# A change to a kernel

A Trainium2 kernel in Tile for eight cores. Each change is traced through the code before it is run; then its result is given, and at the end why.

## The inputs

From the reference program:

~~~python
kernel_name = 'mk_seq_preln_d1_jaxref_r8_d3fe8d'
~~~

The reference program's inputs, by name, type and shape, before any split over the cores:

~~~text
L0_attn_x: bfloat16 [2, 2048, 128]
L0_attn_Wq: bfloat16 [128, 128]
L0_attn_bq: bfloat16 [128]
L0_attn_Wk: bfloat16 [128, 128]
L0_attn_bk: bfloat16 [128]
L0_attn_Wv: bfloat16 [128, 1024]
L0_attn_bv: bfloat16 [1024]
L0_attn_gamma: bfloat16 [128]
L0_attn_beta: bfloat16 [128]
L0_ffn_Wg: bfloat16 [128, 8]
L0_ffn_bg: bfloat16 [8]
L0_ffn_W0: bfloat16 [8, 128, 512]
L0_ffn_b0: bfloat16 [8, 512]
L0_ffn_W1: bfloat16 [8, 128, 512]
L0_ffn_b1: bfloat16 [8, 512]
L0_ffn_W2: bfloat16 [8, 512, 128]
L0_ffn_b2: bfloat16 [8, 128]
~~~

## The kernel

This version passes the check below.

~~~python
import numpy as np
import concourse.bass as bass
import concourse.tile as tile
from concourse import mybir
from concourse.masks import make_identity
F32 = mybir.dt.float32
BF16 = mybir.dt.bfloat16
F16 = mybir.dt.float16
U32 = mybir.dt.uint32
AF = mybir.ActivationFunctionType
OP = mybir.AluOpType
AX = mybir.AxisListType
EPS = 1e-5
SHIFT = 7.0
def input_shard_spec():
    hp = ("core_b", "hbm")
    return {
        "L0_attn_x": ("core_a", None, None),
        "L0_attn_Wq": (None, hp),
        "L0_attn_bq": (hp,),
        "L0_attn_Wk": (None, hp),
        "L0_attn_bk": (hp,),
        "L0_attn_Wv": (None, hp),
        "L0_attn_bv": (hp,),
    }
def kernel(tc, ins, outs):
    nc = tc.nc
    x = ins["L0_attn_x"]
    out = outs[0]
    pe, dve, act, pool, sp = nc.tensor, nc.vector, nc.scalar, nc.gpsimd, nc.sync
    import contextlib
    with contextlib.ExitStack() as st:
        cst = st.enter_context(tc.sbuf_pool(name="cst", bufs=1))
        wrk = st.enter_context(tc.sbuf_pool(name="wrk", bufs=2))
        ppool = st.enter_context(tc.sbuf_pool(name="pp", bufs=6))
        psS = st.enter_context(tc.psum_pool(name="psS", bufs=2))
        psP = st.enter_context(tc.psum_pool(name="psP", bufs=1))
        xt = cst.tile([128, 16, 128], BF16, name="xt")
        xsrc = x[0].rearrange("(p n) d -> p n d", n=16)
        wk = cst.tile([128, 32], BF16, name="wk")
        wq = cst.tile([128, 32], BF16, name="wq")
        wv = cst.tile([128, 256], BF16, name="wv")
        gba = cst.tile([128, 1], BF16, name="gba")
        gbb = cst.tile([128, 1], BF16, name="gbb")
        bqr = cst.tile([1, 32], BF16, name="bqr")
        bvr = cst.tile([1, 256], BF16, name="bvr")
        xr = cst.tile([128, 2, 2, 128], BF16, name="xr")
        sp.dma_start(out=xt[:, 0:4, :], in_=xsrc[:, 0:4, :])
        sp.dma_start(out=gba[:], in_=ins["L0_attn_gamma"][:].rearrange("(p o) -> p o", o=1))
        sp.dma_start(out=wk[:], in_=ins["L0_attn_Wk"][:, :])
        sp.dma_start(out=wq[:], in_=ins["L0_attn_Wq"][:, :])
        sp.dma_start(out=xt[:, 4:8, :], in_=xsrc[:, 4:8, :])
        sp.dma_start(out=gbb[:], in_=ins["L0_attn_beta"][:].rearrange("(p o) -> p o", o=1))
        sp.dma_start(out=bqr[:], in_=ins["L0_attn_bq"][:].rearrange("(o c) -> o c", o=1))
        sp.dma_start(out=wv[:], in_=ins["L0_attn_Wv"][:, :])
        sp.dma_start(out=xt[:, 8:12, :], in_=xsrc[:, 8:12, :])
        sp.dma_start(out=xt[:, 12:16, :], in_=xsrc[:, 12:16, :])
        sp.dma_start(out=bvr[:], in_=ins["L0_attn_bv"][:].rearrange("(o c) -> o c", o=1))
        pid = sp.partition_id()
        xrows = x[0][bass.ds((pid % 4) * 512, 512), :]
        w1s = cst.tile([128, 8, 512], BF16, name="w1s")
        w0s = cst.tile([128, 8, 512], BF16, name="w0s")
        w2s = cst.tile([128, 8, 4, 128], BF16, name="w2s")
        w1b = cst.tile([128, 8, 512], BF16, name="w1b")
        w0b = cst.tile([128, 8, 512], BF16, name="w0b")
        W0, W1, W2 = ins["L0_ffn_W0"], ins["L0_ffn_W1"], ins["L0_ffn_W2"]
        wg = cst.tile([128, 8], BF16, name="wg")
        wgb = cst.tile([128, 8], BF16, name="wgb")
        b2 = cst.tile([8, 128], BF16, name="b2")
        for k in range(2):
            es = slice(4 * k, 4 * k + 4)
            for ws, wb, W in ((w1s, w1b, W1), (w0s, w0b, W0)):
                sp.dma_start(out=ws[0:127, es], in_=W[es, 0:127, :].rearrange("e d h -> d e h"))
                sp.dma_start(out=wb[0:127, es], in_=W[es, 127:128, :].rearrange("e o h -> o e h").broadcast_to([127, 4, 512]))
            if k == 0:
                sp.dma_start(out=w1s[127:128, :, :], in_=ins["L0_ffn_b1"][:, :].unsqueeze(0))
                sp.dma_start(out=w0s[127:128, :, :], in_=ins["L0_ffn_b0"][:, :].unsqueeze(0))
                sp.dma_start(out=xr[:], in_=xrows.rearrange("(h p u) d -> p h u d", h=2, u=2))
                sp.dma_start(out=wg[0:127], in_=ins["L0_ffn_Wg"][0:127, :])
                dve.memset(wgb[:], 0.0)
                sp.dma_start(out=wgb[0:127], in_=ins["L0_ffn_Wg"][127:128, :].broadcast_to([127, 8]))
                sp.dma_start(out=wg[127:128], in_=ins["L0_ffn_bg"][:].unsqueeze(0))
                sp.dma_start(out=b2[:], in_=ins["L0_ffn_b2"][:, :])
        for k in range(2):
            es = slice(4 * k, 4 * k + 4)
            sp.dma_start(out=w2s[:, es], in_=W2[es, :, :].rearrange("e (j p) d -> p e j d", p=128))
        scr = cst.tile([128, 1], F32, name="scr")
        zz = cst.tile([128, 512], BF16, name="zz")
        idb = cst.tile([128, 128], BF16, name="idb")
        idf = cst.tile([128, 128], F32, name="idf")
        amat = cst.tile([128, 128], F32, name="amat")
        gw = cst.tile([128, 128], F32, name="gw")
        wvf = cst.tile([128, 32], F32, name="wvf")
        gv = cst.tile([128, 32], F32, name="gv")
        bvs = cst.tile([1, 32], F32, name="bvs")
        ones1 = cst.tile([1, 128], F32, name="ones1")
        oneb = cst.tile([1, 1], BF16, name="oneb")
        mhalf = cst.tile([128, 8], F32, name="mhalf")
        ebase = cst.tile([128, 1], F32, name="ebase")
        mone = cst.tile([128, 1], F32, name="mone")
        vall = cst.tile([128, 16, 2, 17], F16, name="vall")
        iota = cst.tile([128, 8], F32, name="iota")
        kT = cst.tile([128, 2048], BF16, name="kT")
        qT = [cst.tile([128, 2048], BF16, name=f"qT{h}") for h in range(2)]
        xff = [cst.tile([128, 128], F32, name=f"xff{u}") for u in range(4)]
        ET = mybir.EngineType
        st.enter_context(tc.manual_schedule(engines={ET.PE, ET.Activation, ET.DVE, ET.Pool}))
        dve.memset(idb[:], 0.0)
        pool.affine_select(out=idb[:], in_=idb[:], compare_op=OP.not_equal, fill=1.0, base=0, pattern=[[-1, 128]], channel_multiplier=1)
        dve.memset(scr[:], 1.0)
        act.activation(scr[:], scr[:], AF.Exp)
        dve.memset(zz[:], 0.0)
        def warm(n, tag):
            wm = psP.tile([128, 512], F32, name="wm", tag=tag)
            for _ in range(n):
                pe.matmul(wm[:], zz[:, 0:128], zz[:], start=True, stop=True)
        warm(2, "y")
        warm(2, "h")
        dve.memset(gw[:, 32:96], 0.0)
        dve.tensor_copy(idf[:], idb[:])
        dve.tensor_scalar(amat[:], idf[:], 1.0 / 128.0, None, OP.subtract)
        KPAD = float(np.array([0x3F803F80], dtype=np.uint32).view(np.float32)[0])
        assert -4.0 * SHIFT / 32.0 == -0.875
        QPAD = float(np.array([0xBF60BF60], dtype=np.uint32).view(np.float32)[0])
        def pad(t, c0, c1, v):
            pool.memset(t[96:128, c0 * 512 : c1 * 512].bitcast(F32), v)
        pad(kT, 0, 1, KPAD)
        pad(qT[0], 0, 1, QPAD)
        pool.memset(oneb[:], 1.0)
        pool.memset(mhalf[:], -0.5)
        pool.memset(vall[:], 1.0)
        pool.memset(mone[:], -1.0)
        pool.memset(ones1[:], 1.0)
        pool.memset(ebase[:], 2.718281828459045)
        pad(qT[0], 1, 2, QPAD)
        pad(kT, 1, 4, KPAD)
        for e in range(8):
            pool.memset(iota[:, e : e + 1], float(e))
        for u in range(4):
            pool.memset(xff[u][:, 127:128], 1.0)
        gbf = cst.tile([128, 2], F32, name="gbf")
        wh = cst.tile([128, 3, 96], BF16, name="wh")
        wvh = cst.tile([128, 32], BF16, name="wvh")
        wvl = cst.tile([128, 32], BF16, name="wvl")
        wr3 = cst.tile([128, 2, 96], BF16, name="wr3")
        bq3 = cst.tile([1, 2, 96], BF16, name="bq3")
        wl = cst.tile([128, 3, 96], BF16, name="wl")
        qb = cst.tile([128, 2], F32, name="qb")
        bvb = cst.tile([128, 32], F32, name="bvb")
        xrb = cst.tile([128, 2, 2, 128], F32, name="xrb")
        xT = cst.tile([128, 2048], BF16, name="xT")
        Rb = cst.tile([96, 2048], F32, name="Rb")
        stt_ = cst.tile([128, 16, 6], F32, name="bnst")
        mv = cst.tile([128, 16, 2], F32, name="mv")
        vv = cst.tile([128, 16], F32, name="vv")
        rr = cst.tile([128, 16], F32, name="rr")
        wps = {}
        def prep_w1():
            dve.tensor_copy(gbf[:, 0:1], gba[:])
            dve.tensor_scalar(gw[:, 0:32], wk[:], gbf[:, 0:1], None, OP.mult)
            dve.tensor_scalar(gw[:, 32:128].rearrange("p (h c) -> p h c", c=48)[:, :, 0:16], wq[:].rearrange("p (h c) -> p h c", h=2), gbf[:, 0:1], None, OP.mult)
            wps["k"] = psP.tile([128, 128], F32, name="wps", tag="pv")
            pe.matmul(wps["k"][:, 0:96], amat[:], gw[:, 0:96], start=True, stop=True)
            rep = wps["k"][:, 0:96].rearrange("p (a c) -> p a c", a=3).unsqueeze(2).broadcast_to([128, 3, 3, 32])
            act.copy(wh[:].rearrange("p a (r c) -> p a r c", r=3), rep)
        def prep_w2():
            rep = wps["k"][:, 0:96].rearrange("p (a c) -> p a c", a=3).unsqueeze(2).broadcast_to([128, 3, 3, 32])
            dve.tensor_tensor(wl[:].rearrange("p a (r c) -> p a r c", r=3), rep, wh[:].rearrange("p a (r c) -> p a r c", r=3), OP.subtract)
        def prep_qb():
            pool.memset(wr3[:], 0.0)
            pool.memset(bq3[:], 0.0)
            for h in range(2):
                hs = slice(h * 16, h * 16 + 16)
                pool.tensor_copy(wr3[:, h].rearrange("p (r c) -> p r c", r=3)[:, :, hs], wq[:, hs].unsqueeze(1).broadcast_to([128, 3, 16]))
                pool.tensor_copy(bq3[:, h].rearrange("p (r c) -> p r c", r=3)[:, :, hs], bqr[:, hs].unsqueeze(1).broadcast_to([1, 3, 16]))
        def qb_mm():
            t = psP.tile([128, 2], F32, name="qbp", tag="pv")
            wps["q"] = t
            for h in range(2):
                pe.matmul(t[0:96, h : h + 1], wr3[:, h, :], gbb[:],
                          start=(h == 0), stop=False, skip_group_check=True)
                pe.matmul(t[0:96, h : h + 1], bq3[:, h, :], oneb[:],
                          start=False, stop=(h == 1), skip_group_check=True)
        def prep_qb2():
            dve.tensor_copy(qb[0:96, :], wps["q"][0:96, :])
        def prep_v():
            dve.tensor_copy(gbf[:, 1:2], gbb[:])
            dve.tensor_reduce(wvf[:], wv[:].rearrange("p (c k) -> p c k", k=8), AX.X, OP.add)
            dve.tensor_scalar(gv[:], wvf[:], gbf[:, 0:1], None, OP.mult)
            t = psP.tile([128, 32], F32, name="wvp", tag="pv")
            wps["v"] = t
            pe.matmul(t[:], amat[:], gv[:], start=True, stop=True)
        def prep_v2():
            t = wps["v"]
            dve.tensor_copy(wvh[:], t[:])
            dve.tensor_tensor(wvl[:], t[:], wvh[:], OP.subtract)
        def prep_bv():
            dve.tensor_reduce(bvs[:], bvr[:].rearrange("p (c k) -> p c k", k=8), AX.X, OP.add)
        def prep_bv2():
            t = psP.tile([128, 32], F32, name="bvp", tag="y")
            wps["b"] = t
            pe.matmul(t[:], gbf[:, 1:2].broadcast_to([128, 128]), wvf[:], start=True, stop=False)
            pe.matmul(t[:], ones1[:], bvs[:], start=False, stop=True)
        def prep_bv3():
            dve.tensor_copy(bvb[:], wps["b"][:])
            for h in range(2):
                dve.tensor_tensor(
                    xrb[:, h].rearrange("p u (a b) -> p (u a) b", b=16), xr[:, h].rearrange("p u (a b) -> p (u a) b", b=16),
                    bvb[:, h * 16 : h * 16 + 16].unsqueeze(1).broadcast_to([128, 16, 16]), OP.add)
        def stats(c, now=True):
            ns = range(4 * c, 4 * c + 4)
            cs = slice(4 * c, 4 * c + 4)
            for n in ns:
                dve.bn_stats(stt_[:, n, :], xt[:, n, :])
            for n in ns:
                dve.bn_aggr(mv[:, n, :], stt_[:, n, :])
            dve.tensor_scalar(vv[:, cs], mv[:, cs, 1], 1.0 + EPS, EPS * EPS, OP.mult, OP.add)
            if now:
                rpow(c)
        def rpow(c):
            cs = slice(4 * c, 4 * c + 4)
            pool.tensor_tensor(rr[:, cs], vv[:, cs], mhalf[:, 0:4], OP.pow)
        PT = {}
        def trans(c, eng, tag):
            th = psP.tile([128, 512], BF16, name="th", tag=tag)
            for k in range(4):
                pe.transpose(th[:, k * 128 : k * 128 + 128], xt[:, 4 * c + k, :], idb[:])
            eng(xT[:, c * 512 : c * 512 + 512], th[:])
        def rbc_mm(c, tag="h"):
            rp = psP.tile([128, 512], F32, name="rp", tag=tag)
            PT[("r", c)] = rp
            for k in range(4):
                n = 4 * c + k
                pe.transpose(rp[0:96, k * 128 : k * 128 + 128], rr[:, n : n + 1].broadcast_to([128, 96]), idf[:])
        def rbc_ev(c, eng):
            eng(Rb[:, c * 512 : c * 512 + 512], PT.pop(("r", c))[0:96, :])
        def rbc(c, eng):
            rbc_mm(c)
            rbc_ev(c, eng)
        def proj_mm(j, c, ps):
            sl = slice(c * 512, c * 512 + 512)
            pe.matmul(ps[0:96, :], wh[:, j, :], xT[:, sl], start=True, stop=False)
            pe.matmul(ps[0:96, :], wl[:, j, :], xT[:, sl], start=False, stop=True)
        def proj_tmp(c, ps):
            tmp = wrk.tile([96, 512], F32, name="ptmp", tag="ptmp", bufs=3)
            dve.tensor_tensor(tmp[:], ps[0:96, :], Rb[:, c * 512 : c * 512 + 512], OP.mult)
            return tmp
        def proj_hi(j, c, tmp, eng):
            sl = slice(c * 512, c * 512 + 512)
            if j == 0:
                (act.copy if eng is act else eng.tensor_copy)(kT[0:96, sl], tmp[:])
            elif eng is act:
                act.activation(qT[j - 1][0:96, sl], tmp[:], AF.Identity, bias=qb[0:96, j - 1 : j])
            else:
                eng.tensor_scalar(qT[j - 1][0:96, sl], tmp[:], qb[0:96, j - 1 : j], None, OP.add)
        def proj_lo(j, c, tmp, eng):
            sl = slice(c * 512, c * 512 + 512)
            if j == 0:
                eng.tensor_tensor(kT[64:96, sl], tmp[64:96, :], kT[64:96, sl], OP.subtract)
            else:
                dst = qT[j - 1][32:64, sl]
                eng.scalar_tensor_tensor(dst, tmp[32:64, :], qb[32:64, j - 1 : j], dst, OP.add, OP.subtract)
        def proj_a(j, c, tag):
            ps = psP.tile([128, 512], F32, name="pj", tag=tag)
            proj_mm(j, c, ps)
            PT[(j, c)] = proj_tmp(c, ps)
        def proj_b(j, c, hi, lo):
            tmp = PT.pop((j, c))
            proj_hi(j, c, tmp, hi)
            proj_lo(j, c, tmp, lo)
        def proj_all(j, c, tag, hi, lo):
            ps = psP.tile([128, 512], F32, name="pj", tag=tag)
            proj_mm(j, c, ps)
            tmp = proj_tmp(c, ps)
            proj_hi(j, c, tmp, hi)
            proj_lo(j, c, tmp, lo)
        def vproj(c, tag):
            vp = psP.tile([128, 8, 32], F32, name="vp", tag=tag)
            PT[("v", c)] = vp
            for k in range(8):
                n = 8 * c + k
                tsl = slice(n * 128, n * 128 + 128)
                pe.matmul(vp[:, k, :], xT[:, tsl], wvh[:], start=(k == 0), stop=False, skip_group_check=True)
                pe.matmul(vp[:, k, :], xT[:, tsl], wvl[:], start=False, stop=(k == 7), skip_group_check=True)
        def vproj_b(c):
            cs = slice(8 * c, 8 * c + 8)
            vp = PT.pop(("v", c))
            dve.tensor_tensor(vall[:, cs, :, 0:16], vp[:].rearrange("p k (h c) -> p k h c", h=2),
                              rr[:, cs].unsqueeze(2).unsqueeze(3).broadcast_to([128, 8, 2, 16]), OP.mult)
        wgf = cst.tile([128, 8], F32, name="wgf")
        b2f = cst.tile([8, 128], BF16, name="b2f")
        def prep_expert(e):
            for ws, wb in ((w1s, w1b), (w0s, w0b)):
                pool.tensor_tensor(ws[0:127, e, :], ws[0:127, e, :], wb[0:127, e, :], OP.subtract)
        def prep_gate():
            pool.tensor_tensor(wgf[:], wg[:], wgb[:], OP.subtract)
            pool.tensor_scalar(b2f[:], b2[:], 2.0, None, OP.mult)
        P_ = {}
        S_ = {}
        PV = {}
        ST = {}
        def qk(un, st, keep=0):
            hl, u = un // 2, un % 2
            s = psS.tile([128, 1024], F32, name="S", tag="S")
            if keep:
                pe.matmul(s[:, 0:keep], kT[:, 0:128], qT[0][:, 0:keep], start=True, stop=True)
            for k, (i, c) in enumerate(st):
                o = u * 1024 + c * 512
                pe.matmul(s[:, k * 512 : k * 512 + 512], kT[:, i * 128 : i * 128 + 128], qT[hl][:, o : o + 512], start=True, stop=True)
            S_[(un, tuple(st))] = s
        def ex(un, st):
            s = S_.pop((un, tuple(st)))
            p = ppool.tile([128, 1024], F16, name="p", tag="p")
            act.activation(p[:], s[:], AF.Exp, scale=0.25)
            P_[(un, tuple(st))] = p
        def pvs(un, st, stop=False):
            hl = un // 2
            first = un not in PV
            if first:
                PV[un] = psP.tile([128, 8, 17], F32, name="pvt", tag="pv")
            pv = PV[un]
            p = P_.pop((un, tuple(st)))
            for k, (i, c) in enumerate(st):
                for m in range(4):
                    pe.matmul(pv[:, c * 4 + m, :], p[:, k * 512 + m * 128 : k * 512 + m * 128 + 128], vall[:, i, hl, :],
                              start=(first and k == 0 and m == 0), stop=stop, skip_group_check=True)
        def pre_a(un):
            hl, u = un // 2, un % 2
            pv = PV.pop(un)
            rec = wrk.tile([128, 8], F32, name="rec")
            dve.reciprocal(rec[:], pv[:, :, 16])
            x1 = wrk.tile([128, 128], F32, name="x1")
            x1v = x1[:].rearrange("p (a b) -> p a b", a=8)
            dve.tensor_tensor(x1v, pv[:, :, 0:16], rec[:].unsqueeze(2).broadcast_to([128, 8, 16]), OP.mult)
            ST[un] = dict(x1=x1)
        def pre_a2(un):
            hl, u = un // 2, un % 2
            x1 = ST[un]["x1"]
            (pool if un in (1, 2) else dve).tensor_tensor(x1[:], x1[:], xrb[:, hl, u, :], OP.add)
        def pre_a3(un):
            x1 = ST[un]["x1"]
            bs = wrk.tile([128, 6], F32, name="bs")
            m2 = wrk.tile([128, 2], F32, name="m2")
            dve.bn_stats(bs[:], x1[:])
            dve.bn_aggr(m2[:], bs[:])
            ve = wrk.tile([128, 1], F32, name="ve")
            (pool if un in (1, 2) else dve).tensor_scalar(ve[:], m2[:, 1:2], EPS, None, OP.add)
            rs = wrk.tile([128, 1], F32, name="rs")
            pool.tensor_tensor(rs[:], ve[:], mhalf[:, 0:1], OP.pow)
            ST[un].update(m2=m2, rs=rs)
        def pre_b(un):
            d = ST[un]
            xn = xff[un]
            (pool if un in (1, 2) else dve).tensor_scalar(xn[:, 0:127], d["x1"][:, 0:127], d["m2"][:, 0:1], d["rs"][:], OP.subtract, OP.mult)
        def pre_c(un, tag="y"):
            d = ST[un]
            xn = xff[un]
            tp = psP.tile([128, 128], F32, name="tp", tag=tag)
            pe.transpose(tp[:], xn[:], idf[:])
            xTb = wrk.tile([128, 128], BF16, name="xTb")
            xTf = wrk.tile([128, 128], F32, name="xTf")
            dve.tensor_copy(xTb[:], tp[:])
            dve.tensor_copy(xTf[:], tp[:])
            d["xTb"], d["xTf"] = xTb, xTf
        def gate_a(un, tag="y"):
            d = ST[un]
            lg = psP.tile([128, 8], F32, name="lg", tag=tag)
            pe.matmul(lg[:], d["xTf"][:], wgf[:], start=True, stop=True)
            lgs = wrk.tile([128, 8], F32, name="lgs")
            dve.tensor_copy(lgs[:], lg[:])
            m8 = wrk.tile([128, 8], F32, name="m8")
            i8 = wrk.tile([128, 8], U32, name="i8")
            dve.max(m8[:], lgs[:])
            dve.max_index(i8[:], m8[:], lgs[:])
            d["m8"], d["i8"] = m8, i8
        def gate_b(un):
            d = ST[un]
            m8, i8 = d["m8"], d["i8"]
            df = wrk.tile([128, 1], F32, name="df")
            pool.tensor_tensor(df[:], m8[:, 1:2], m8[:, 0:1], OP.subtract)
            e_ = wrk.tile([128, 1], F32, name="ex")
            pool.tensor_tensor(e_[:], ebase[:], df[:], OP.pow)
            idx = wrk.tile([128, 2], F32, name="idx")
            pool.tensor_copy(idx[:], i8[:, 0:2])
            sm = wrk.tile([128, 1], F32, name="sm")
            pool.tensor_scalar(sm[:], e_[:], 1.0, 2.0 if un < 3 else 1.0, OP.add, OP.mult)
            w1 = wrk.tile([128, 1], F32, name="w1")
            pool.tensor_tensor(w1[:], sm[:], mone[:], OP.pow)
            w2 = wrk.tile([128, 1], F32, name="w2")
            pool.tensor_tensor(w2[:], w1[:], e_[:], OP.mult)
            c1 = wrk.tile([128, 8], F32, name="c1")
            cc = wrk.tile([128, 8], F32, name="cc")
            pool.tensor_scalar(c1[:], iota[:], idx[:, 0:1], w1[:], OP.is_equal, OP.mult)
            pool.tensor_scalar(cc[:], iota[:], idx[:, 1:2], w2[:], OP.is_equal, OP.mult)
            pool.tensor_tensor(cc[:], cc[:], c1[:], OP.add)
            ccb = wrk.tile([128, 8], BF16, name="ccb")
            pool.tensor_copy(ccb[:], cc[:])
            d["cc"], d["ccb"] = cc, ccb
        def gate_c(un, tag="y"):
            d = ST[un]
            ct = psP.tile([8, 128], BF16, name="ct", tag=tag)
            pe.transpose(ct[:], d["ccb"][:], idb[:])
            cts = wrk.tile([8, 128], BF16, name="cts")
            dve.tensor_copy(cts[:], ct[:])
            d["cts"] = cts
        def gate_d(un, tag="y"):
            d = ST[un]
            bp = psP.tile([128, 128], F32, name="bp", tag=tag)
            pe.matmul(bp[:], d["cts"][:], (b2f if un < 3 else b2)[:], start=True, stop=True)
            dve.tensor_tensor(d["x1"][:], d["x1"][:], bp[:], OP.add)
        def ffn_upg(un, e, big=False):
            d = ST[un]
            if big:
                gh = psS.tile([128, 1024], F32, name="S", tag="S")
                g, h = gh[:, 0:512], gh[:, 512:1024]
            else:
                g = psP.tile([128, 512], F32, name="g", tag="g")[:]
                h = psP.tile([128, 512], F32, name="h", tag="h")[:]
            d[("gh", e)] = (g, h)
            for j in range(4):
                pe.matmul(g[:, j * 128 : j * 128 + 128], w1s[:, e, j * 128 : j * 128 + 128], d["xTb"][:], start=(j == 0), stop=(j == 3), skip_group_check=True)
        def ffn_uph(un, e):
            d = ST[un]
            h = d[("gh", e)][1]
            for j in range(4):
                pe.matmul(h[:, j * 128 : j * 128 + 128], w0s[:, e, j * 128 : j * 128 + 128], d["xTb"][:], start=(j == 0), stop=(j == 3), skip_group_check=True)
        def ffn_nl(un, e):
            d = ST[un]
            g, h = d.pop(("gh", e))
            if un == 3:
                sl = wrk.tile([128, 512], BF16, name="sl")
                act.activation(sl[:], g, AF.Silu)
                if e % 2 == 1:
                    hc = wrk.tile([128, 512], BF16, name="hc")
                    act.copy(hc[:], h)
                    h = hc[:]
                d[("s", e)] = (sl, h)
            else:
                t = wrk.tile([128, 512], F32, name="t")
                act.activation(t[:], g, AF.Tanh, scale=0.5)
                s = wrk.tile([128, 512], F32, name="s")
                dve.scalar_tensor_tensor(s[:], t[:], 1.0, g, OP.add, OP.mult)
                d[("s", e)] = (s, h)
        def ffn_nl2(un, e):
            d = ST[un]
            s, h = d.pop(("s", e))
            uu = wrk.tile([128, 512], BF16, name="uu")
            dve.tensor_tensor(uu[:], s[:], h, OP.mult)
            d[("u", e)] = uu
        def ffn_down(un, e, tag="y"):
            d = ST[un]
            uu = d.pop(("u", e))
            y = psP.tile([128, 128], F32, name="yt", tag=tag)
            for j in range(4):
                pe.matmul(y[:], uu[:, j * 128 : j * 128 + 128], w2s[:, e, j, :], start=(j == 0), stop=(j == 3))
            d[("y", e)] = y
        def ffn_acc(un, e):
            d = ST[un]
            y = d.pop(("y", e))
            acc = d["x1"]
            if e == 7:
                acc = cst.tile([128, 128], BF16, name=f"res{un}")
                d["res"] = acc
            dve.scalar_tensor_tensor(acc[:], y[:], d["cc"][:, e : e + 1], d["x1"][:], OP.mult, OP.add)
        outr = out[:, :, :].rearrange("b s d -> (b s) d").rearrange("(r h p u) d -> h u p r d", r=8, h=2, u=2)
        def send(un):
            hl, u = un // 2, un % 2
            res = ST[un]["res"]
            ev = cst.tile([128, 8, 128], BF16, name=f"ev{un}")
            with tc.collective(replica_groups=[list(range(8))], shared_outs=[ev[:]], sems=1) as cc:
                (recv,) = cc.sems
                cc.remote_dma_broadcast_einops(ev[:], res[:], remote_sem=recv, repeat="R p f -> S p R f")
                cc.wait_inc(recv, 16, acquire=[ev[:]])
            sp.dma_start(out=outr[hl, u], in_=ev[:])
        acp, dcp = act.copy, dve.tensor_copy
        A = [[(0, 0), (1, 0)], [(2, 0), (3, 0)], [(0, 1), (1, 1)], [(2, 1), (3, 1)]]
        F = [[(i, 0), (i, 1)] for i in range(16)]
        trans(0, acp, "g")
        stats(0)
        warm(3, "h")
        prep_w1()
        trans(1, acp, "y")
        prep_qb()
        rbc(0, acp)
        stats(1)
        prep_w2()
        k0 = psS.tile([128, 1024], F32, name="S", tag="S")
        q0 = psS.tile([128, 1024], F32, name="S", tag="S")
        proj_mm(0, 0, k0[:, 0:512])
        proj_mm(1, 0, q0[:, 0:512])
        qb_mm()
        rbc_mm(1)
        warm(4, "y")
        tk = proj_tmp(0, k0[:, 0:512])
        tq = proj_tmp(0, q0[:, 0:512])
        proj_hi(0, 0, tk, act)
        prep_qb2()
        stats(2, False)
        proj_hi(1, 0, tq, act)
        proj_lo(0, 0, tk, pool)
        rpow(2)
        rbc_ev(1, acp)
        trans(2, acp, "g")
        trans(3, acp, "pv")
        proj_lo(1, 0, tq, dve)
        p1 = psP.tile([128, 512], F32, name="pj", tag="y")
        p2 = psP.tile([128, 512], F32, name="pj", tag="h")
        proj_mm(1, 1, p1)
        proj_mm(0, 1, p2)
        qk(0, A[0])
        ex(0, A[0])
        qk(0, A[1])
        rbc_mm(2, "g")
        tq = proj_tmp(1, p1)
        tk = proj_tmp(1, p2)
        p1 = psP.tile([128, 512], F32, name="pj", tag="y")
        proj_mm(0, 2, p1)
        rbc_ev(2, acp)
        ex(0, A[1])
        proj_hi(1, 1, tq, dve)
        proj_lo(1, 1, tq, dve)
        proj_hi(0, 1, tk, dve)
        proj_lo(0, 1, tk, pool)
        p2 = psP.tile([128, 512], F32, name="pj", tag="h")
        proj_mm(0, 3, p2)
        qk(0, A[2])
        ex(0, A[2])
        prep_v()
        tk = proj_tmp(2, p1)
        qk(0, A[3])
        ex(0, A[3])
        prep_v2()
        proj_hi(0, 2, tk, dve)
        proj_lo(0, 2, tk, pool)
        p1 = psP.tile([128, 512], F32, name="pj", tag="y")
        proj_mm(1, 2, p1)
        vproj(0, "pv")
        vproj_b(0)
        prep_bv()
        stats(3)
        qk(0, F[4])
        ex(0, F[4])
        tq = proj_tmp(2, p1)
        proj_hi(1, 2, tq, dve)
        proj_lo(1, 2, tq, dve)
        pvs(0, A[0])
        pvs(0, A[1])
        qk(0, F[5])
        ex(0, F[5])
        pvs(0, A[2])
        pvs(0, A[3])
        qk(0, F[6])
        ex(0, F[6])
        rbc_mm(3, "g")
        rbc_ev(3, acp)
        vproj(1, "y")
        tk = proj_tmp(3, p2)
        proj_hi(0, 3, tk, dve)
        proj_lo(0, 3, tk, pool)
        vproj_b(1)
        pad(qT[0], 2, 4, QPAD)
        prep_gate()
        pvs(0, F[4])
        qk(0, F[7])
        ex(0, F[7])
        pvs(0, F[5])
        qk(0, F[8])
        ex(0, F[8])
        pvs(0, F[6])
        qk(0, F[9])
        seq = [(un, F[i]) for un in range(4) for i in range(16)]
        ev = {}
        def at(g, f, *a):
            ev.setdefault(g, []).append((f, a))
        at(9, proj_a, 1, 3, "h")
        at(10, proj_b, 1, 3, dve, dve)
        for c in range(4):
            g = (10, 12, 14, 15)[c]
            at(g, proj_a, 2, c, "gyhg"[c])
            at(g + 1, proj_b, 2, c, dve, dve)
        at(13, prep_bv2)
        at(13, prep_bv3)
        for e in range(5):
            at(9 + e, prep_expert, e)
        at(11, pad, qT[1], 0, 4, QPAD)
        at(17, prep_expert, 5)
        at(18, prep_expert, 6)
        at(21, prep_expert, 7)
        for un in range(3):
            o = 16 * (un + 1)
            at(o, pre_a, un)
            at(o, pre_a2, un)
            at(o, pre_a3, un)
            at(o, pre_b, un)
            at(o + 3, pre_c, un)
            at(o + 4, gate_a, un)
            at(o + 4, gate_b, un)
            at(o + 10, gate_c, un)
            at(o + 12, gate_d, un)
            for e in range(8):
                at(o + 4 + 2 * e, ffn_upg, un, e)
                at(o + 4 + 2 * e, ffn_uph, un, e)
                at(o + 4 + 2 * e, ffn_nl, un, e)
                at(o + 4 + 2 * e, ffn_nl2, un, e)
                g = o + 7 + 2 * e
                at(g, ffn_down, un, e)
                at(g, ffn_acc, un, e)
            at(o + 23, send, un)
        order = (gate_c, gate_d, ffn_uph, pre_c, pre_a2, ffn_nl, pre_a3, pre_b, gate_a, gate_b, ffn_nl2, ffn_down, ffn_acc)
        for g in range(9, 64):
            evs = ev.get(g, [])
            def run(*fs):
                for f, a in evs:
                    if f in fs:
                        f(*a)
            ex(*seq[g])
            run(ffn_upg)
            if g == 9:
                pvs(*seq[7])
            pvs(*seq[g - 1], stop=(g % 16 == 0))
            run(pre_a)
            if g + 1 < 64:
                qk(*seq[g + 1], keep=256 if g < 20 else 0)
            for f in order:
                run(f)
            for f, a in evs:
                if f not in order and f not in (ffn_upg, pre_a):
                    f(*a)
        rest = [x for g in range(64, 80) for x in ev.get(g, [])]
        def rem(f, e):
            for f_, a in rest:
                if f_ is f and a[1] == e:
                    f(*a) if f is not ffn_upg else f(*a, True)
        def wsm(n):
            wm = psP.tile([128, 512], F32, name="wms", tag="pv")
            for _ in range(n):
                pe.matmul(wm[:], zz[:, 0:128], zz[:], start=True, stop=True)
        rem(ffn_upg, 6)
        rem(ffn_uph, 6)
        pvs(*seq[63], stop=True)
        pre_a(3)
        rem(ffn_nl, 6)
        pre_a2(3)
        pre_a3(3)
        rem(ffn_upg, 7)
        rem(ffn_uph, 7)
        rem(ffn_nl, 7)
        rem(ffn_down, 5)
        rem(ffn_acc, 5)
        pre_b(3)
        wsm(3)
        pre_c(3, "h")
        rem(ffn_nl2, 6)
        gate_a(3, "g")
        ffn_upg(3, 0, True)
        ffn_uph(3, 0)
        rem(ffn_down, 6)
        ffn_nl(3, 0)
        rem(ffn_nl2, 7)
        rem(ffn_acc, 6)
        gate_b(3)
        ffn_nl2(3, 0)
        rem(ffn_down, 7)
        ffn_upg(3, 1, True)
        ffn_uph(3, 1)
        rem(ffn_acc, 7)
        send(2)
        ffn_nl(3, 1)
        yt = ("y", "g", "h")
        for e in range(8):
            if e + 1 < 8:
                ffn_nl2(3, e + 1)
            ffn_down(3, e, yt[e % 3])
            if e + 2 < 8:
                ffn_upg(3, e + 2, True)
                ffn_uph(3, e + 2)
                ffn_nl(3, e + 2)
            ffn_acc(3, e)
            if e == 3:
                gate_c(3, "pv")
            if e == 4:
                gate_d(3, "pv")
        send(3)
~~~

## The check

Each version is built for the chip and then run in the instruction-level simulator with its race detector on. The run must end, and the outputs must be finite and agree with the reference within bounds. A version can fail by a data race, a semaphore race, a deadlock, NaN or inf, wrong values, a read of memory that it has not written, or a refusal by the build. The simulator fills memory that was never written with NaN and refuses most reads of bytes that still belong to an earlier tile. Tile gives a tile its slot at its first write; tiles of one tag take their slots in the order in which the code first writes them, while other ready work may be reordered; a deadlock over slots is found when the kernel is built.

## Change 1, to the kernel above

~~~diff
--- before.py
+++ after.py
@@ -31,7 +31,7 @@
     import contextlib
     with contextlib.ExitStack() as st:
         cst = st.enter_context(tc.sbuf_pool(name="cst", bufs=1))
-        wrk = st.enter_context(tc.sbuf_pool(name="wrk", bufs=2))
+        wrk = st.enter_context(tc.sbuf_pool(name="wrk", bufs=4))
         ppool = st.enter_context(tc.sbuf_pool(name="pp", bufs=6))
         psS = st.enter_context(tc.psum_pool(name="psS", bufs=2))
         psP = st.enter_context(tc.psum_pool(name="psP", bufs=1))
@@ -100,6 +100,11 @@
         mone = cst.tile([128, 1], F32, name="mone")
         vall = cst.tile([128, 16, 2, 17], F16, name="vall")
         iota = cst.tile([128, 8], F32, name="iota")
+        okt = [cst.tile([128, 8], BF16, name=f"okt{k}") for k in range(2)]
+        gd1 = cst.tile([128, 8], BF16, name="gd1")
+        gd2 = cst.tile([128, 8], BF16, name="gd2")
+        onec = cst.tile([128, 1], BF16, name="onec")
+        idh = cst.tile([128, 128], F16, name="idh")
         kT = cst.tile([128, 2048], BF16, name="kT")
         qT = [cst.tile([128, 2048], BF16, name=f"qT{h}") for h in range(2)]
         xff = [cst.tile([128, 128], F32, name=f"xff{u}") for u in range(4)]
@@ -138,6 +143,10 @@
             pool.memset(iota[:, e : e + 1], float(e))
         for u in range(4):
             pool.memset(xff[u][:, 127:128], 1.0)
+        for u in range(2):
+            pool.memset(okt[u][:], 1.0)
+        pool.memset(onec[:], 1.0)
+        pool.tensor_copy(idh[:], idb[:])
         gbf = cst.tile([128, 2], F32, name="gbf")
         wh = cst.tile([128, 3, 96], BF16, name="wh")
         wvh = cst.tile([128, 32], BF16, name="wvh")
@@ -332,7 +341,70 @@
             x1 = wrk.tile([128, 128], F32, name="x1")
             x1v = x1[:].rearrange("p (a b) -> p a b", a=8)
             dve.tensor_tensor(x1v, pv[:, :, 0:16], rec[:].unsqueeze(2).broadcast_to([128, 8, 16]), OP.mult)
-            ST[un] = dict(x1=x1)
+            ST[un] = dict(x1=x1, rec=rec, silu=un == 3)
+        def check(un):
+            rec = ST[un]["rec"]
+            pool.tensor_scalar(gd1[:], rec[:], 1.6e-5, None, OP.is_gt)
+            pool.tensor_scalar(gd2[:], rec[:], 16.0, None, OP.is_lt)
+            pool.tensor_tensor(gd1[:], gd1[:], gd2[:], OP.mult)
+            pool.tensor_tensor(okt[un // 3][:], okt[un // 3][:], gd1[:], OP.mult)
+        def verdict(k, tag):
+            v = psP.tile([1, 8], F32, name="vd", tag=tag)
+            pe.matmul(v[:], onec[:], okt[k][:], start=True, stop=True)
+            f = cst.tile([1, 1], F32, name=f"vf{k}")
+            dve.tensor_reduce(f[:], v[:], AX.X, OP.add)
+            fi = cst.tile([1, 1], mybir.dt.int32, name=f"vi{k}")
+            dve.tensor_scalar(fi[:], f[:], 1023.5, None, OP.is_lt)
+            return nc.values_load(fi[0:1, 0:1], min_val=0, max_val=1)
+        def slow_att(un):
+            hl, u = un // 2, un % 2
+            pv = psP.tile([128, 8, 17], F32, name="pvt", tag="pv")
+            PV[un] = pv
+            for m in range(8):
+                qs = qT[hl][:, u * 1024 + m * 128 : u * 1024 + m * 128 + 128]
+                mx = wrk.tile([128, 4], F32, name="mx")
+                def score(c):
+                    sc = psP.tile([128, 512], F32, name="sc", tag="gh"[c % 2])
+                    pe.matmul(sc[:], qs, kT[:, c * 512 : c * 512 + 512], start=True, stop=True)
+                    return sc
+                for c in range(4):
+                    dve.tensor_reduce(mx[:, c : c + 1], score(c)[:], AX.X, OP.max)
+                nm = wrk.tile([128, 1], F32, name="nm")
+                dve.tensor_reduce(nm[:], mx[:], AX.X, OP.max)
+                dve.tensor_scalar(nm[:], nm[:], -0.25, None, OP.mult)
+                for c in range(4):
+                    p = wrk.tile([128, 512], F16, name="p2")
+                    act.activation(p[:], score(c)[:], AF.Exp, scale=0.25, bias=nm[:])
+                    pt = psP.tile([128, 512], F16, name="pt", tag="y")
+                    for j in range(4):
+                        pe.transpose(pt[:, j * 128 : j * 128 + 128], p[:, j * 128 : j * 128 + 128], idh[:])
+                    ps = wrk.tile([128, 512], F16, name="ps")
+                    dve.tensor_copy(ps[:], pt[:])
+                    for j in range(4):
+                        i = c * 4 + j
+                        pe.matmul(pv[:, m, :], ps[:, j * 128 : j * 128 + 128], vall[:, i, hl, :],
+                                  start=(m == 0 and i == 0), stop=(m == 7 and i == 15), skip_group_check=True)
+        def slow(un):
+            keep = ST[un]["res"]
+            slow_att(un)
+            pre_a(un)
+            ST[un]["silu"] = True
+            pre_a2(un)
+            pre_a3(un)
+            pre_b(un)
+            pre_c(un)
+            gate_a(un)
+            gate_b(un)
+            gate_c(un)
+            gate_d(un)
+            ST[un]["res"] = keep
+            for e in range(8):
+                ffn_upg(un, e)
+                ffn_uph(un, e)
+                ffn_nl(un, e)
+                ffn_nl2(un, e)
+                ffn_down(un, e)
+                ffn_acc(un, e)
         def pre_a2(un):
             hl, u = un // 2, un % 2
             x1 = ST[un]["x1"]
@@ -383,7 +455,7 @@
             idx = wrk.tile([128, 2], F32, name="idx")
             pool.tensor_copy(idx[:], i8[:, 0:2])
             sm = wrk.tile([128, 1], F32, name="sm")
-            pool.tensor_scalar(sm[:], e_[:], 1.0, 2.0 if un < 3 else 1.0, OP.add, OP.mult)
+            pool.tensor_scalar(sm[:], e_[:], 1.0, 1.0 if d["silu"] else 2.0, OP.add, OP.mult)
             w1 = wrk.tile([128, 1], F32, name="w1")
             pool.tensor_tensor(w1[:], sm[:], mone[:], OP.pow)
             w2 = wrk.tile([128, 1], F32, name="w2")
@@ -406,7 +478,7 @@
         def gate_d(un, tag="y"):
             d = ST[un]
             bp = psP.tile([128, 128], F32, name="bp", tag=tag)
-            pe.matmul(bp[:], d["cts"][:], (b2f if un < 3 else b2)[:], start=True, stop=True)
+            pe.matmul(bp[:], d["cts"][:], (b2 if d["silu"] else b2f)[:], start=True, stop=True)
             dve.tensor_tensor(d["x1"][:], d["x1"][:], bp[:], OP.add)
         def ffn_upg(un, e, big=False):
             d = ST[un]
@@ -427,7 +499,7 @@
         def ffn_nl(un, e):
             d = ST[un]
             g, h = d.pop(("gh", e))
-            if un == 3:
+            if d["silu"]:
                 sl = wrk.tile([128, 512], BF16, name="sl")
                 act.activation(sl[:], g, AF.Silu)
                 if e % 2 == 1:
@@ -459,8 +531,9 @@
             y = d.pop(("y", e))
             acc = d["x1"]
             if e == 7:
-                acc = cst.tile([128, 128], BF16, name=f"res{un}")
-                d["res"] = acc
+                if "res" not in d:
+                    d["res"] = cst.tile([128, 128], BF16, name=f"res{un}")
+                acc = d["res"]
             dve.scalar_tensor_tensor(acc[:], y[:], d["cc"][:, e : e + 1], d["x1"][:], OP.mult, OP.add)
         outr = out[:, :, :].rearrange("b s d -> (b s) d").rearrange("(r h p u) d -> h u p r d", r=8, h=2, u=2)
         def send(un):
@@ -605,7 +678,7 @@
                 g = o + 7 + 2 * e
                 at(g, ffn_down, un, e)
                 at(g, ffn_acc, un, e)
-            at(o + 23, send, un)
+            at(o + 2, check, un)
         order = (gate_c, gate_d, ffn_uph, pre_c, pre_a2, ffn_nl, pre_a3, pre_b, gate_a, gate_b, ffn_nl2, ffn_down, ffn_acc)
         for g in range(9, 64):
             evs = ev.get(g, [])
@@ -664,7 +737,13 @@
         ffn_upg(3, 1, True)
         ffn_uph(3, 1)
         rem(ffn_acc, 7)
-        send(2)
+        check(3)
+        fA = verdict(0, "pv")
+        with tc.If(fA != 0, preferred_fallthrough_block=False):
+            for un in range(3):
+                slow(un)
+        for un in range(3):
+            send(un)
         ffn_nl(3, 1)
         yt = ("y", "g", "h")
         for e in range(8):
@@ -680,4 +759,8 @@
                 gate_c(3, "pv")
             if e == 4:
                 gate_d(3, "pv")
+            if e == 5:
+                fB = verdict(1, "pv")
+        with tc.If(fB != 0, preferred_fallthrough_block=False):
+            slow(3)
         send(3)
~~~

### Trace

**Step 1. Hunks in order.**
- `wrk` goes from `bufs=2` to `bufs=4`; `ptmp` keeps its own `bufs=3`.
- New constants in `cst`: `okt0/1`, `gd1`, `gd2`, `onec`, `idh`.
- New Pool fills: `okt`, `onec` to 1.0; `idh` copied from `idb`.
- `pre_a` stores `rec` and `silu`. New functions: `check`, `verdict` (PSUM `vd`, SBUF `vf{k}`, `vi{k}`, a register value), `slow_att` (tags `pv`, `g`, `h`, `y`; wrk `mx`, `nm`, `p2`, `ps`), `slow`.
- `gate_b`, `gate_d`, `ffn_nl` select on `d["silu"]` instead of `un`.
- `ffn_acc` reuses `d["res"]` if present.
- `send` at `o + 23` is replaced by `check` at `o + 2`.
- Before unit 3's tail: `check(3)`, `verdict(0, "pv")`, `tc.If` over `slow(0..2)`, then three sends.
- At `e == 5`, `verdict(1, "pv")`; before `send(3)`, `tc.If` over `slow(3)`.

**Step 2. Space.** The larger wrk tags are `x1` 512, `xTb` 256, `xTf` 512, `cts` 256, `sl` 1024, `hc` 1024, `t` 2048, `s` 2048, `uu` 1024, `p2` 1024, `ps` 1024: 10752 bytes. About 22 small tags at 32 bytes add 704. Four slots give about 45.8 KB, plus `ptmp` 6 KB. `cst` is near 94 KB (five FFN weight tiles 40960, `kT`/`qT` 12288, `Rb` 8192, four `ev` 8192 and the rest), `pp` 12288. The sum is near 158 KB, well under the roughly 208 KiB left usable per partition in the Trainium skill's SBUF page. PSUM gets no new tag: `S` takes 2 slots of 2 banks, and `y`, `h`, `g`, `pv` one each, 8 banks.

**Step 3. Who writes the new constants first?** `okt`, `onec` and `idh` are written by Pool in the preamble, and `idb` is finished by Pool's `affine_select` before `idh` reads it. `gd1` and `gd2` are written in `check` before the product reads them. `rec` is written in `pre_a` at `o`, and `check` runs at `o + 2` (18, 34, 50) in the loop's final branch, since it is in neither `order` nor the excluded pair. Pool reads only SBUF there, so its lack of PSUM access is not touched.

**Step 4. The verdict by numbers.** `onec` [128,1] as lhsT and `okt` [128,8] as rhs give [1,8]; each entry is 128 when all rows pass, and the row sum is 1024. `1024 < 1023.5` is 0, so `fA != 0` is false. Does the drawn input pass the band? The pad contributes 32 × −0.875 × 0.25 = −7 to the exponent, so a row sum is about 2048 × e⁻⁷ ≈ 1.9 times the mean exponential; `rec` is then near 0.5 for moderate scores, inside 1.6e-5 to 16. Units 0..2 use `okt[0]`, unit 3 `okt[1]`. `fi` is int32 in SBUF, written by DVE before the load.

**Step 5. Does `pv` have room for `vd`?** Before verdict 0, `pvt` of unit 3 was last read by `pre_a(3)`, and `wsm(3)`'s tile has only its writers. Both precede `vd`. At `e == 5`, `ct` (e=3) and `bp` (e=4) have had their DVE reads issued. DVE's reduce then frees `vd`. Inside the first `If` the single-slot tags `y`, `g`, `h` are also free: `yt` of expert 7 was read by `rem(ffn_acc, 7)`, `lg` by the `lgs` copy, `tp` by the `xTb`/`xTf` copies.

**Step 6. Tiles held across the first branch.** Unit 3 holds `x1`, `xTb`, `cc`, `ccb`, one `uu` (expert 0), and the `S` tile of expert 1. `slow` uses `big=False`, so it never asks for `S`. It makes 24 `uu` tiles while one older `uu` cannot be released until `ffn_down(3, 0)` after the branch. Does this close a cycle? Slots come from a free pool, so three remain to circulate, each released by its own `ffn_down` inside the branch. `cc`, `x1` and `xTb` need one slot per slow unit beside unit 3's, and four exist. A strict ring would stall at the fourth new `uu`, but the stated allocator is a free pool.

**Step 7. `slow_att` slots.** `pv` stays held while `sc` alternates `g`/`h` and `pt` takes `y`. For m=0, c=0: matmul to `g`, max read, freed; c=1 to `h`; c=2 waits for `g`'s reader, already issued. In the second pass `score(c)` is read by the Exp, `pt` by the copy to `ps`. For m=7, c=3 the last matmul has i=15. `pt` is F16 as its input is, the form a transpose needs. `start` only at m=0, i=0 clears the bank's bits, and other columns then overwrite first and accumulate after, as the PSUM page states. `pre_a` drops `pv` before `pre_c` takes `y`.

**Step 8. Python names in the slow path.** `keep = ST[un]["res"]` exists: expert 7's `ffn_acc` of units 0 and 1 runs at g = 37 and 53, that of unit 2 by `rem(ffn_acc, 7)`, and unit 3's at the loop's end. `pre_a` replaces the dict with `silu` false for units below 3, then `slow` sets it true before `gate_b`, `gate_d` and `ffn_nl`; `res` is restored before experts. The factor of 2 follows: Silu takes 1.0 and `b2`, Tanh takes 2.0 and `b2f`. On the fast path `silu=un == 3` reproduces the former choice exactly.

**Step 9. Moved sends.** Do they still follow their producers? `res0` and `res1` are complete long before, `res2` by the same line as earlier, and the sends sit outside the `If`, so no core can skip a broadcast that its peers await. Each has its own `ev{un}` and collective block with one `recv`, waiting for 16. The order 0, 1, 2, 3 is equal on all cores. `rem` tests `f_ is f` before `a[1]`, so one-argument events cannot raise an index error.

**Step 10. Branches under manual scheduling.** The `If` blocks stand inside `manual_schedule`, and all engines need the loaded value. How the builder combines these is not printed. The `If` is a discrete unit, and Tile generates the waits for `fi` and `res`. Every tile that `slow` writes and that is used afterwards (`res`) was also written before, so the untaken branch leaves no unwritten bytes for `send`.

**Step 11. Weighing.** No certain fault appears. The riskiest new access is the set of slots allocated in the branch while unit 3's `uu` is live; `bufs=4` with free-pool allocation closes it. A remaining risk is a builder refusal of the register load or branch in manual scheduling, or a slot cycle. The forecast is a pass with the fast path taken.

Verdict before the run: it passes the check (chance of passing: 70 in 100).

### Result

The version deadlocked.

~~~text
concourse.bass_interp.DeadlockException: Deadlock detected!
Tile uu_2841 (needed by I-2165, BassTileConditionalBlock from kernel.py::742) is waiting for a slot of tag 'uu' (without tag= or offset=, a tile's tag is its name) of pool 'wrk' (bufs=4); only 1 of that tag's slots is held (by uu_2123), but this control-flow block can't start until as many are free as its body uses.
If the tiles on a line above must be live at the same time, raise bufs= for their tag or give some of them another tag.
Core 0, ins I-4661, InstRemoteDMABroadcastHostgenTriggerAnt from kernel.py::543 deadlocked waiting for instruction I-2165, BassTileConditionalBlock from kernel.py::742 to start in instruction I-4661
Core 0, ins I-4662, InstRegisterAlu from kernel.py::543 deadlocked waiting for instruction I-4661, InstRemoteDMABroadcastHostgenTriggerAnt from kernel.py::543 to start in instruction I-4662
Core 0, ins I-4663, InstRemoteDMABroadcastHostgenTriggerAnt from kernel.py::545 deadlocked waiting for instruction I-2996, InstTensorScalarPtr from kernel.py::537 to complete in instruction I-4663
Core 0, ins I-4663, InstRemoteDMABroadcastHostgenTriggerAnt from kernel.py::545 deadlocked waiting for instruction I-4661, InstRemoteDMABroadcastHostgenTriggerAnt from kernel.py::543 to complete in instruction I-4663
Core 0, ins I-4663, InstRemoteDMABroadcastHostgenTriggerAnt from kernel.py::545 deadlocked waiting for instruction I-4662, InstRegisterAlu from kernel.py::543 to start in instruction I-4663
Core 0, ins I-4664, InstRemoteWaitInc from kernel.py::546 deadlocked waiting for instruction I-4663, InstRemoteDMABroadcastHostgenTriggerAnt from kernel.py::545 to complete in instruction I-4664
Core 0, ins I-4664, InstRemoteWaitInc from kernel.py::546 deadlocked waiting for instruction I-4661, InstRemoteDMABroadcastHostgenTriggerAnt from kernel.py::543 to start in instruction I-4664
[cut]
~~~

## Trying a fix

The message says that the first `tc.If` (line 742) cannot start: its body uses tag `uu`, pool `wrk` has `bufs=4`, and one slot is held by `uu_2123`. Before the branch `ffn_nl2(3, 0)` writes unit 3's expert 0 tile, which `ffn_down(3, 0)` reads only after it. The body makes 3 × 8 = 24 `uu` tiles, likely counted as all four slots; 4 + 1 exceeds 4. Placing `slow(un)` between that write and read set this off. The body needs slots no outer tile holds. Deferring the product would merely hold `sl` instead, also made 24 times; more `bufs` might be counted in full again. So the body's `uu` gets its own tag. `x1`, `xTb`, `cc` and `ccb` need three plus one held, which fits. The second branch finds none held. The message is cut after the sends.

~~~diff
--- before.py
+++ after.py
@@ -517,5 +517,5 @@
             d = ST[un]
             s, h = d.pop(("s", e))
-            uu = wrk.tile([128, 512], BF16, name="uu")
+            uu = wrk.tile([128, 512], BF16, name="uu", tag="uus" if d["silu"] and un < 3 else "uu")
             dve.tensor_tensor(uu[:], s[:], h, OP.mult)
             d[("u", e)] = uu
~~~

On the fast path units 0 to 2 have `silu` false and keep `uu`; in the first branch they use `uus`, which nothing outside holds, so all its slots are free at entry. Four slots of 1024 bytes raise the estimated 158 KB to about 162 KB. The remaining risk is a fault hidden so far: another tag counted above its three body tiles, or the register load and branches under manual scheduling. A pass is likelier than not. Chance of passing: 77 in 100.

The patched version passed the check.

The run confirms that the branch gets its slots once its body's `uu` tiles have their own tag, and that both register loads and branches build; the patched version was not run on a chip. It cures the fault and gives up only SBUF space. It does not show how the body's slots are counted, nor, if both branches stay untaken, what `slow` computes. Counted as three body tiles and one held, `x1`, `xTb`, `cc` and `ccb` have no slot to spare, but they need no edit now.

## Why change 1 failed

The deciding rule comes from the message: a branch block must find free, before it starts, the slots that its body uses, so in a manually ordered stream a tile whose only reader stands behind the block cannot give its slot back in time. The original kernel had no branch: there each `uu` waited only for an earlier `ffn_down`, which protected these lines.

On a chip. The build stops while the instructions are being ordered, so no program exists and nothing reaches a chip.

The trace in hindsight. Step 6 found the right tile and asked the right question, then closed it with "Slots come from a free pool, so three remain to circulate, each released by its own `ffn_down` inside the branch". That left out that the block can't start until as many slots are free as its body uses. The check's line that a tile gets its slot at its first write does not say when a branch block can start.

Step 10 wrote "The `If` is a discrete unit" but drew no consequence for slots. Set beside Step 6's own count, it made the block's start the thing to test. The exact slot rule appears only in the message, yet the order of `ffn_nl2(3, 0)`, the `If` and `ffn_down(3, 0)` was printed.

Step 11 repeats the error in "`bufs=4` with free-pool allocation closes it". It still listed a slot cycle as a remaining risk, and that is what happened. The other listed risk, a refusal of the register load or branch, did not occur: the patched version keeps both. Step 2 overcounts the small `wrk` tags: there are 19, not about 22, so they add 608 bytes a slot and not 704, which leaves its conclusion on space unchanged. The event indices in Steps 3 and 8 recount correctly.

To carry over. When a `tc.If` is put into a manually ordered stream, list each tag with a tile written before the block and read after it, and check that the slots left free cover all that the body uses of that tag, since the block can't start until as many are free.
